# A change to a kernel

A Trainium2 kernel in raw Bass. Each change is traced through the code before it is run; then its result is given, and at the end why.

## The inputs

From the reference program:

~~~python
kernel_name = 'mk_xattn_ffn_d2_seqx_r8_5f4de2'
~~~

The reference program's inputs, by name, type and shape:

~~~text
x: float32 [4, 512, 128]
ctx_1024: float32 [4, 77, 128]
L0_xattn_w_sim: float32 [384]
L0_xattn_b_sim: float32 [1]
L0_xattn_W_qv: float32 [512, 128]
L0_xattn_b_qv: float32 [128]
L0_ffn_Wqkv: float32 [6, 128, 3072]
L0_ffn_q_scale: float32 [6, 64]
L0_ffn_k_scale: float32 [6, 64]
L0_ffn_Wo: float32 [6, 1024, 128]
L0_ffn_ln_g: float32 [6, 128]
L0_ffn_ln_b: float32 [6, 128]
L0_ffn_W1: float32 [6, 128, 682]
L0_ffn_b1: float32 [6, 682]
L0_ffn_W2: float32 [6, 341, 128]
L0_ffn_b2: float32 [6, 128]
L1_xattn_Wq: float32 [128, 128]
L1_xattn_Wkv: float32 [16, 128]
L1_xattn_Wc: float32 [128, 128]
L1_ffn_centroids: float32 [8, 128]
L1_ffn_ln_g: float32 [8, 128]
L1_ffn_ln_b: float32 [8, 128]
L1_ffn_w1: float32 [8, 128, 512]
L1_ffn_b1: float32 [8, 512]
L1_ffn_w2: float32 [8, 512, 128]
L1_ffn_b2: float32 [8, 128]
~~~

## The kernel

This version passes the check below. Parts that the changes do not touch are left out, as marked.

~~~python
from contextlib import ExitStack
import numpy as np
import concourse.bass as bass
from concourse import mybir
fp32 = mybir.dt.float32
bf16 = mybir.dt.bfloat16
u32 = mybir.dt.uint32
i32 = mybir.dt.int32
ALU = mybir.AluOpType
ACT = mybir.ActivationFunctionType
AX = mybir.AxisListType
P = 128
B = 4
TILES = 4
NT = B * TILES
# ... lines 16 to 22 left out
WIN = 32
# ... lines 24 to 31 left out
EXPERTS = 8
FF = 512
FCH = FF // P
C_IDENT = 0
C_ONES = C_IDENT + P
C_ROW0 = C_ONES + P
C_BAND = C_ROW0 + P
C_IOTA = C_BAND + 2 * LOOK
# ... lines 40 to 68 left out
class Memory:
    def __init__(self, nc, ctx, part):
        self.nc, self.ctx, self.part, self.sems = nc, ctx, part, []
    def sb(self, name, shape, dt=fp32):
        return self.ctx.enter_context(self.nc.sbuf_tensor(f"{self.part}_{name}", shape, dt))
    def bank(self, name):
        return self.ctx.enter_context(self.nc.psum_tensor(f"{self.part}_bank_{name}", [P, 512], fp32))
    def sem(self, name):
        s = self.ctx.enter_context(self.nc.semaphore(f"{self.part}_{name}"))
        self.sems.append(s)
        return s
# ... lines 80 to 85 left out
def wait(eng, sem, value):
    if isinstance(value, int) and value <= 0:
        return
    eng.wait_ge(sem, value)
# ... lines 90 to 93 left out
def split(a, inner):
    return a.rearrange("p (a b) -> p a b", b=inner)
def repeat_mid(a, n):
    return a.rearrange("p (o c) -> p o c", o=1).to_broadcast([a.shape[0], n, a.shape[1]])
def repeat_last(a, n):
    return a.rearrange("p (h o) -> p h o", o=1).to_broadcast([a.shape[0], a.shape[1], n])
def cross_attention(nc, const, X, XS, load_next, ctx_h, w_sim, b_sim, W_qv, b_qv, x_h, const_h):
    with ExitStack() as es:
# ... lines 102 to 152 left out
        ones = const[:, C_ONES:C_ONES + P]
        NIN = 6
        with nc.Block() as block:
# ... lines 156 to 170 left out
            def _(pool):
                nc.gpsimd.memset(mhalf[:, :], -0.5).then_inc(half_set, 1)
                pool.wait_ge(half_set, 1)
                def first(b):
# ... lines 175 to 200 left out
            def _(act):
# ... lines 202 to 218 left out
                def weights(b):
                    act.wait_ge(max_neg, b + 1)
                    nc.scalar.activation(bw[:, b, :], nm[:, b, :], ACT.Exp, bias=nmx[:, b:b + 1], scale=-1.0,
                                         accum_out=bsum[:, b:b + 1]).then_inc(batt, 1)
# ... lines 223 to 462 left out
HALF = P // 2
# ... lines 464 to 546 left out
        at = (l % 2) * W_ALL + start
# ... lines 548 to 553 left out
class Front:
    def __init__(self, wts):
        used = 0
# ... lines 557 to 561 left out
        at = {}
# ... lines 563 to 581 left out
def windowed_layers(nc, const, X, XS, wts, front, ctx_h, Wq, Wkv, Wc, cent, const_h, sorted_h, Wqkv, q_scale, k_scale, Wo, ln_g, ln_b, W1, b1, W2, b2):
    with ExitStack() as es:
# ... lines 584 to 610 left out
        total = m.sb("sum", [P, 2, 8])
# ... lines 612 to 650 left out
        def weights(layer, start, n):
            at = (layer % 2) * W_ALL + start
            return wts[:, at:at + n]
# ... lines 654 to 657 left out
        homes, used = {}, 0
# ... lines 659 to 667 left out
        with nc.Block() as block:
# ... lines 669 to 720 left out
            def _(pool):
# ... lines 722 to 726 left out
                def table(l):
# ... lines 728 to 941 left out
            def _(dve):
# ... lines 943 to 946 left out
                for r in range(2):
                    rows = slice(r * HALF, r * HALF + WIN)
# ... lines 949 to 1011 left out
                def hidden(j, c):
                    w = chunk(c)
                    if j == 0 and c == 0:
                        dve.wait_ge(ffn_in, 16 * NF)
                    dve.wait_ge(up_full, 6 * j + HCH + c + 1)
                    dve.wait_ge(gelu_done, HCH * j + c + 1)
                    nc.vector.scalar_tensor_tensor(hid[0:w, c, :], bk_proj[(HCH + c) % 2][0:w, :],
                                                   b1T[0:w, j // B, c:c + 1], hid[0:w, c, :],
                                                   ALU.add, ALU.mult).then_inc(hid_done, 1)
# ... lines 1021 to 1121 left out
            def _(pe):
# ... lines 1123 to 1159 left out
                def scores(u):
# ... lines 1161 to 1167 left out
                    for c in range(4):
                        for r in range(2):
                            rows, to = slice(r * HALF, (r + 1) * HALF), slice(c * WIN, (c + 1) * WIN)
# ... lines 1171 to 1173 left out
                    for q in range(2):
                        for w in range(TILES):
                            at = q * 256 + (w % 2) * 128 + (w // 2) * LOOK
                            for c in range(4):
                                for r in range(2):
                                    rows, to = slice(r * HALF, (r + 1) * HALF), slice(c * WIN, (c + 1) * WIN)
# ... lines 1180 to 1191 left out
                def pv(u):
# ... lines 1193 to 1199 left out
                    for w in range(2):
                        for p in range(PAIRS):
                            for r in range(2):
                                rows = slice(r * HALF, (r + 1) * HALF)
# ... lines 1204 to 1311 left out
                def first_counts():
                    bank, one = home("f_counts", TURNS - 2), front.one
                    take(bank, fn_done, 1)
                    ones, row0 = const[:, C_ONES:C_ONES + P], const[:, C_ROW0:C_ROW0 + P]
# ... lines 1316 to 1365 left out
BLOCKS = NT + EXPERTS - 1
REGION = EXPERTS * NT + EXPERTS - 1
ROW = 2 * P + 2
# ... lines 1369 to 1374 stand in the diff
        xv, sv = X[:, :], XS[:, :]
        wqT, wcT, cT, mk, mkd, own = front.wqT, front.wcT, front.cT, front.mk, front.mkd, front.own
# ... lines 1377 to 1406 left out
        gb = m.sb("ln_g", [EXPERTS, P])
        bb = m.sb("ln_b", [EXPERTS, P])
        b1s = m.sb("b1", [EXPERTS, FF])
# ... lines 1410 to 1420 left out
        rows = m.sb("token_rows", [P, NT, ROW])
# ... lines 1422 to 1426 left out
        cum = m.sb("tokens_before", [P, NT + 1, EXPERTS])
        ranks = m.sb("ranks", [P, TILES, EXPERTS])
        ex = m.sb("exp", [P, NT])
        ex1 = m.sb("exp1", [P, NT])
# ... lines 1431 to 1441 stand in the diff
        idf = m.sb("block_expert_f", [P, BLOCKS])
        ids = m.sb("block_expert", [P, BLOCKS], i32)
        place = m.sb("block_place", [P, BLOCKS], i32)
        row = m.sb("rows", [P, NT, EXPERTS])
# ... lines 1446 to 1448 left out
        oh = m.sb("block_onehot", [EXPERTS, BLOCKS])
        colv = m.sb("block_columns", [P, 2 + FCH, BLOCKS])
        xin = m.sb("sorted_in", [P, BLOCKS, ROW])
# ... lines 1452 to 1456 left out
        bk_l = [m.bank(f"logits{n}") for n in range(4)]
        bk_t = [m.bank("turned0"), m.bank("turned1")]
        bk_o, bk_y = m.bank("attended"), m.bank("out")
        bk_p = bk_l[3]
        bk_in, bk_h = [bk_l[0], bk_l[1], bk_y], [[bk_l[2], bk_t[0]], [bk_t[1], bk_o]]
        names = ("half_set", "x_done", "st_done", "stats_", "ve_done",
                 "rstd_", "normed_", "piece_full", "piece_done", "q_done", "top_done",
                 "pick_done", "pickf_done", "one_done", "pres_done", "mks_done", "mk0_done",
                 "mkp_done", "mkd_done", "kbd_done", "v_done", "low_set", "nm_set", "lg_full",
                 "lmax_done", "max_full", "max_done", "pt_full", "pt_done", "ov_full", "ov_done", "ot_full", "ri_done", "o_done",
                 "o2_full", "o2_done", "y_full", "y_done")
        (half_set, x_done, st_done, stats, ve_done,
         rstd, normed, piece_full, piece_done, q_done, top_done,
         pick_done, pickf_done, one_done, pres_done, mks_done, mk0_done,
         mkp_done, mkd_done, kbd_done, v_done, low_set, nm_set, lg_full,
         lmax_done, max_full, max_done, pT_full, pT_done, ov_full, ov_done, ot_full, ri_done, o_done,
         o2_full, o2_done, y_full, y_done) = [m.sem(n) for n in names]
        names = ("table_in", "up_in", "e_in", "cum_set", "rst_done", "rstats_", "rve_done", "rrstd_", "z_done", "rst2_done",
# ... lines 1475 to 1486 stand in the diff
        ident = const[:, C_IDENT:C_IDENT + P]
        ones = const[:, C_ONES:C_ONES + P]
        row0 = const[:, C_ROW0:C_ROW0 + P]
        iota = const[:, C_IOTA:C_IOTA + 80]
        upper, tokens = extra[:, 0:P], extra[:, P:P + NT]
        sorted_rows = sorted_h.rearrange("(i p) d -> p i d", p=P)
        out_rows = out_h.rearrange("b s d -> (b s) d")
        scale = float(np.float32(1.0) / np.sqrt(XDH).astype(np.float32))
        half = P // 2
        sides = (slice(0, half), slice(half, P))
        maxes = (slice(half, half + SIDE), slice(0, SIDE))
# ... lines 1498 to 1501 left out
        first = [lot.start for lot in LOTS]
        size = [len(lot) for lot in LOTS]
        LAST = NT + 4
# ... lines 1505 to 1507 left out
        ready = [lot.stop + 1 for lot in LOTS]
        def route(u, after):
            return [k for k in range(len(LOTS)) if ready[k] + after == u]
        pieces = []
        before, where = [], {}
        for u in range(LAST + 2):
# ... lines 1514 to 1521 stand in the diff
        nth = {p: n + 1 for n, p in enumerate(pieces)}
        def bank_in(i):
# ... lines 1524 to 1528 left out
        def tiles_of(a, k):
            return a[:, first[k] * P:(first[k] + size[k]) * P]
        with nc.Block() as block:
            @block.sync
            def _(sp):
                sp.dma_start(extra[:, :], const_h[:, C_BEFORE:C_BEFORE + P + NT]).then_inc(up_in, 16)
                sp.dma_start(gb[:, :], ln_g).then_inc(table_in, 16)
                sp.dma_start(bb[:, :], ln_b).then_inc(table_in, 16)
                sp.dma_start(b1s[:, :], b1).then_inc(table_in, 16)
                sp.dma_start(b2w[:, :, :], b2.rearrange("(o e) n -> o e n", o=1).to_broadcast([P, EXPERTS, P])).then_inc(table_in, 16)
                for e in range(EXPERTS):
                    sp.dma_start(w1s[:, e, :], w1[e, :, :]).then_inc(e_in, 16)
                    sp.dma_start(split(w2s[:, e, :], P), w2[e, :, :].rearrange("(f p) n -> p f n", p=P)).then_inc(e_in, 16)
# ... lines 1542 to 1548 stand in the diff
            def _(pool):
                nc.gpsimd.memset(mhalf[:, :], -0.5).then_inc(half_set, 1)
                pool.wait_ge(half_set, 1)
# ... lines 1552 to 1556 left out
                def by_head(b):
# ... lines 1558 to 1560 left out
                    for a in range(2):
                        last = nc.gpsimd.tensor_tensor(out=kbd[:, b % 2, a, :, :], in0=repeat_mid(mkd[:, a, :], SIDE),
                                                       in1=repeat_last(own[:, a, :], CTX), op=ALU.mult)
                    last.then_inc(kbd_done, 1)
                def route_first(k):
# ... lines 1566 to 1569 left out
                    nc.gpsimd.tensor_tensor(out=rrs[:, at], in0=rve[:, at], in1=mhalf[:, 0:size[k]], op=ALU.pow).then_inc(rrstd, 1)
                def route_second(k):
# ... lines 1572 to 1575 left out
                    nc.gpsimd.tensor_tensor(out=rrs2[:, at], in0=rve2[:, at], in1=mhalf[:, 0:size[k]], op=ALU.pow).then_inc(rrstd2, 1)
                def row_parts(k):
# ... lines 1578 to 1582 left out
                    for u in LOTS[k]:
                        last = nc.gpsimd.tensor_scalar(rows[:, u, 0:P], cols(sv, u * P, P), rmv2[:, u, 0:1], rrs2[:, u:u + 1],
                                                       ALU.subtract, ALU.mult)
                    last.then_inc(xn_done, 1)
                def scatter(k, part=slice(None)):
                    pool.wait_ge(token_done, 1)
                    if k < LATE:
                        pool.wait_ge(sum_done, k + 1)
                        pool.wait_ge(xn_done, k + 1)
                    else:
                        pool.wait_ge(late_sum_done, k - LATE + 1)
                        pool.wait_ge(late_xn_done, k - LATE + 1)
                    pool.wait_ge(alpha_done, k + 1)
# ... lines 1596 to 1602 stand in the diff
                    pool.indirect_dma_start(out_rows, bass.IndirectOffsetOnAxis(ap=xin[:, i, 2 * P + 1:ROW].bitcast(u32), axis=0),
                                            y[:, i % 4, :], None, bounds_check=NT * P - 1, oob_is_err=False).then_inc(stored[i % 4], 16)
# ... lines 1605 to 1609 left out
                nc.gpsimd.memset(cum[:, 0, :], 0.0).then_inc(cum_set, 1)
                pool.wait_ge(up_in, 16)
                nc.gpsimd.tensor_copy(rows[:, :, 2 * P + 1].bitcast(u32), tokens).then_inc(token_done, 1)
                for u in range(LAST + 2):
# ... lines 1614 to 1639 left out
                for n in range(4):
                    pool.wait_ge(stored[n], 16 * len(range(n, BLOCKS, 4)))
            @block.scalar
            def _(act):
                def normed_t(b):
                    act.wait_ge(piece_full, nth["normed", b])
                    nc.scalar.activation(zT[:, :], bk_p[:, :], ACT.Copy).then_inc(piece_done, 1)
                def queries(b):
                    act.wait_ge(piece_full, nth["queries", b])
                    act.wait_ge(low_set, 2)
                    nc.scalar.activation(queries_of(b), bk_p[:, :], ACT.Copy).then_inc(q_done, 1)
                    nc.scalar.activation(stack(0, b)[sides[0], :], bk_p[sides[0], :], ACT.Copy)
                    nc.scalar.activation(stack(1, b)[sides[1], :], bk_p[sides[1], :], ACT.Copy).then_inc(piece_done, 1)
                def scores(b):
                    act.wait_ge(piece_full, nth["scores", b])
                    wait(act, pick_done, b - 1)
                    nc.scalar.activation(sc[:, :], bk_p[:, 0:TILES * CTX], ACT.Copy).then_inc(piece_done, 1)
                def counts(b):
                    act.wait_ge(piece_full, nth["counts", b])
                    wait(act, mkd_done, b - 1)
                    nc.scalar.activation(cs[:, :], bk_p[:, :], ACT.Copy).then_inc(piece_done, 1)
                def route_t(k):
                    act.wait_ge(piece_full, nth["route", k])
                    nc.scalar.activation(rzT[:, 0:size[k] * P], bk_p[:, 0:size[k] * P], ACT.Copy).then_inc(piece_done, 1)
                def affinity(k):
                    act.wait_ge(piece_full, nth["affine", k])
                    wait(act, rpick_done, k)
                    nc.scalar.activation(aff[:, 0:size[k], :], split(bk_p[:, 0:size[k] * EXPERTS], EXPERTS), ACT.Copy).then_inc(piece_done, 1)
# ... lines 1668 to 1671 left out
                def ranked(k):
                    act.wait_ge(piece_full, nth["rank", k])
                    wait(act, row_done, k)
                    nc.scalar.activation(ranks[:, 0:size[k], :], split(bk_p[:, 0:size[k] * EXPERTS], EXPERTS), ACT.Copy).then_inc(piece_done, 1)
                def highest(u):
                    b, t = u // TILES, u % TILES
                    act.wait_ge(max_full, u + 1)
                    for a in range(2):
                        last = nc.scalar.activation(stack(a, b)[maxes[a], t * P:(t + 1) * P], bk_l[0][maxes[a], 384:384 + P], ACT.Copy)
                    last.then_inc(max_done, 1)
                def probs_t(u, q):
                    act.wait_ge(pT_full, 4 * u + q + 1)
                    wait(act, ov_full, u - 1)
                    nc.scalar.activation(pT[:, u % 2, q, :], bk_t[q % 2][0:CTX, :], ACT.Exp).then_inc(pT_done, 1)
                def attended(u):
                    act.wait_ge(ov_full, u + 1)
                    wait(act, ot_full, u)
                    nc.scalar.activation(oc[:, :], bk_o[:, :], ACT.Copy).then_inc(ov_done, 1)
                def attended_tt(u):
                    act.wait_ge(o2_full, u + 1)
                    wait(act, y_full, u)
                    nc.scalar.activation(oT[:, :], bk_y[:, 0:P], ACT.Copy).then_inc(o2_done, 1)
# ... lines 1694 to 1700 stand in the diff
                                         ACT.Copy).then_inc(ow_done, 1)
# ... lines 1702 to 1708 stand in the diff
                    last.then_inc(ra_done, 1)
                highest(0)
                for u in range(LAST + 2):
# ... lines 1712 to 1738 left out
                        route_t(k)
                    if u + 1 < NT:
# ... lines 1741 to 1750 stand in the diff
                            weights(i + 2)
            @block.vector
            def _(dve):
# ... lines 1754 to 1764 left out
                def normalise(b):
                    dve.wait_ge(rstd, b)
                    dve.wait_ge(stats, b)
                    if b >= 3:
                        dve.wait_ge(piece_full, nth["normed", b - 2])
# ... lines 1770 to 1773 left out
                def best(b):
                    dve.wait_ge(piece_done, nth["scores", b])
# ... lines 1776 to 1785 left out
                    if b > 1:
                        dve.wait_ge(piece_full, nth["counts", b - 1])
                    nc.vector.tensor_tensor(one[:, :, :], repeat_mid(iota[:, 0:CTX], TILES), repeat_last(pickf[:, :], CTX),
                                            ALU.is_equal).then_inc(one_done, 1)
                def keys(b):
                    dve.wait_ge(piece_done, nth["counts", b])
# ... lines 1792 to 1829 left out
                def route_stats(k):
                    dve.wait_ge(y_done, first[k] + size[k])
# ... lines 1832 to 1854 left out
                def route_best(k):
                    at = slice(first[k], first[k] + size[k])
                    dve.wait_ge(piece_done, nth["affine", k])
# ... lines 1858 to 1861 left out
                    for n, u in enumerate(LOTS[k]):
# ... lines 1863 to 1867 left out
                    nc.vector.tensor_tensor(rone[:, at, :], repeat_mid(iota[:, 0:EXPERTS], size[k]), repeat_last(rpickf[:, at], EXPERTS),
                                            ALU.is_equal).then_inc(rone_done, 1)
                    dve.wait_ge(rone_done, k + 1)
                    for u in LOTS[k]:
                        if u == 0:
                            dve.wait_ge(cum_set, 1)
                        wait(dve, cum_done, u)
                        nc.vector.tensor_tensor(cum[:, u + 1, :], cum[:, u, :], rone[:, u, :], ALU.add).then_inc(cum_done, 1)
# ... lines 1876 to 1882 stand in the diff
                    dve.wait_ge(row_done, k + 1)
                    nc.vector.tensor_tensor(rowm[:, at, :], row[:, at, :], rone[:, at, :], ALU.mult).then_inc(rowm_done, 1)
                    dve.wait_ge(exp1_done, k + 1)
                    nc.vector.reciprocal(rows[:, at, 2 * P], ex1[:, at]).then_inc(alpha_done, 1)
                    dve.wait_ge(rowm_done, k + 1)
                    nc.vector.tensor_reduce(posf[:, at], rowm[:, at, :], AX.X, ALU.add).then_inc(posf_done, 1)
                    dve.wait_ge(posf_done, k + 1)
                    nc.vector.tensor_copy(pos[:, at], posf[:, at]).then_inc(pos_done, 1)
                def row_parts(k):
                    at = slice(first[k], first[k] + size[k])
                    dve.wait_ge(z_done, k + 1)
                    nc.vector.tensor_tensor(rows[:, at, P:2 * P], split(tiles_of(xv, k), P), split(tiles_of(sv, k), P),
                                            ALU.add).then_inc(late_sum_done, 1)
                    dve.wait_ge(rrstd2, k + 1)
                    for u in LOTS[k]:
# ... lines 1898 to 1936 stand in the diff
                    dve.wait_ge(h_full, i + 1)
                    wait(dve, r_full, i - 2)
                    for f in range(2, FCH):
                        last = nc.vector.tensor_scalar(hT[:, i % 3, f * P:(f + 1) * P], bk_h[i % 2][1][:, (f - 2) * P:(f - 1) * P],
                                                       colv[:, 2 + f, i:i + 1], 0.0, ALU.add, ALU.max)
                    last.then_inc(rb_done, 1)
# ... lines 1943 to 1949 stand in the diff
                        dve.wait_ge(stored[i % 4], 16 * (i // 4))
                    nc.vector.scalar_tensor_tensor(y[:, i % 4, :], b2w[:, bass.ds(e, 1), :].rearrange("p o n -> p (o n)"),
                                                   xin[:, i, 2 * P:2 * P + 1], xin[:, i, P:2 * P], ALU.mult, ALU.add).then_inc(pre_done, 1)
                def result(i):
                    dve.wait_ge(r_full, i + 1)
                    dve.wait_ge(pre_done, i + 1)
                    nc.vector.scalar_tensor_tensor(y[:, i % 4, :], bank_out(i)[:, 0:P], xin[:, i, 2 * P:2 * P + 1], y[:, i % 4, :],
                                                   ALU.mult, ALU.add).then_inc(r_done, 1)
# ... lines 1958 to 1963 stand in the diff
                highest(0)
                normalise(1)
                for u in range(LAST + 2):
                    b, t = u // TILES, u % TILES
                    if u + 1 < NT:
                        highest(u + 1)
                    if 2 <= u < NT + 2:
# ... lines 1971 to 1976 stand in the diff
                        keys(b + 1)
                    for k in route(u, 3):
# ... lines 1979 to 1981 left out
                    for k in route(u, 2):
                        if k >= LATE:
                            row_parts(k)
                        route_best(k)
# ... lines 1986 to 2006 stand in the diff
                    if t == 1 and b + 2 < B:
                        statistics(b + 2)
# ... lines 2009 to 2011 left out
            def _(pe):
                def piece_bank(kind, b):
                    wait(pe, piece_done, nth[kind, b] - 1)
                    if (kind, b) in where:
                        pe.wait_ge(lmax_done, 4 * min(where[kind, b] + 2, NT))
                def normed_t(b):
# ... lines 2018 to 2021 left out
                    last.then_inc(piece_full, 1)
                def queries(b):
                    piece_bank("queries", b)
                    pe.wait_ge(piece_done, nth["normed", b])
                    nc.tensor.matmul(bk_p[:, :], wqT[:, :], zT[:, :], start=True, stop=True).then_inc(piece_full, 1)
                def scores(b):
# ... lines 2028 to 2032 left out
                    last.then_inc(piece_full, 1)
                def counts(b):
# ... lines 2035 to 2042 left out
                    last.then_inc(piece_full, 1)
                def route_t(k):
# ... lines 2045 to 2048 left out
                    last.then_inc(piece_full, 1)
# ... lines 2050 to 2065 left out
                def logits(u):
# ... lines 2067 to 2070 left out
                    for g in (0, 2, 1, 3):
# ... lines 2072 to 2074 left out
                        if g == 3:
                            wait(pe, piece_done, before[max(u - 1, 0)])
# ... lines 2077 to 2079 left out
                def highest(u):
                    pe.wait_ge(lmax_done, 4 * u + 4)
                    nc.tensor.transpose(bk_l[0][:, 384:384 + P], nm[:, u % 2, :], ident).then_inc(max_full, 1)
                def probs_t(u, q):
# ... lines 2084 to 2086 left out
                    wait(pe, pT_done, 4 * u + q - 1)
# ... lines 2088 to 2092 left out
                def attended(u):
                    pe.wait_ge(pT_done, 4 * u + 4)
                    wait(pe, ov_done, u)
# ... lines 2096 to 2099 left out
                def by_token(u):
                    pe.wait_ge(ov_done, u + 1)
                    wait(pe, y_done, u)
# ... lines 2103 to 2109 left out
                    pe.wait_ge(o2_done, u + 1)
                    nc.tensor.matmul(bk_y[:, P:2 * P], oT[:, :], wcT[:, :], start=True, stop=True).then_inc(y_full, 1)
                def total():
# ... lines 2113 to 2130 stand in the diff
                    pe.wait_ge(ow_done, i + 1)
                    wait(pe, ra_done, i - 1)
                    wait(pe, rb_done, i - 1)
                    for f in range(FCH):
                        last = nc.tensor.matmul(bk_h[i % 2][f // 2][:, (f % 2) * P:(f % 2 + 1) * P],
                                                ow[:, i % 2, f * P:(f + 1) * P], xT[:, i % 2, :], start=True, stop=True)
                    last.then_inc(h_full, 1)
                def result(i):
# ... lines 2139 to 2145 stand in the diff
                                                start=(f == 0), stop=(f == FCH - 1))
                    last.then_inc(r_full, 1)
                logits(0)
                highest(0)
                for u in range(LAST + 2):
# ... lines 2151 to 2181 left out
                    if u + 1 < NT:
                        highest(u + 1)
                    if u < NT:
# ... lines 2185 to 2209 stand in the diff
        X = es.enter_context(nc.sbuf_tensor("residual", [P, NT * P], fp32))
        XS = es.enter_context(nc.sbuf_tensor("stream", [P, NT * P], fp32))
        const = es.enter_context(nc.sbuf_tensor("const_tables", [P, C_ALL], fp32))
        wts = es.enter_context(nc.sbuf_tensor("layer_weights", [P, 2 * W_ALL], fp32))
        ffn = {n: a["L0_ffn_" + n] for n in ("Wqkv", "q_scale", "k_scale", "Wo", "ln_g", "ln_b", "W1", "b1", "W2", "b2")}
        def load_first(sp, sem):
            load_layer(nc, sp, wts, 0, sem, ffn["Wqkv"], ffn["Wo"], ffn["W1"], ffn["W2"])
        cross_attention(nc, const, X, XS, load_first, a["ctx_1024"], a["L0_xattn_w_sim"], a["L0_xattn_b_sim"], a["L0_xattn_W_qv"],
                        a["L0_xattn_b_qv"], a["x"], a["constants"])
        front = Front(wts)
        windowed_layers(nc, const, X, XS, wts, front, a["ctx_1024"], a["L1_xattn_Wq"], a["L1_xattn_Wkv"], a["L1_xattn_Wc"],
                        a["L1_ffn_centroids"], a["constants"], sorted_h, *ffn.values())
        gathered_mixture(nc, const, X, XS, wts, front, a["constants"],
# ... lines 2223 to 2239 left out
~~~

## The check

Each version is built for the chip and then run in the instruction-level simulator with its race detector on. The run must end, and the outputs must be finite and agree with the reference within bounds. A version can fail by a data race, a semaphore race, a deadlock, NaN or inf, wrong values, a read of memory that it has not written, or a refusal by the build. The simulator fills memory that was never written with NaN and refuses most reads of bytes that still belong to an earlier tile. The race detector takes semaphore waits and drains, with what follows from them, as order. Queue order serves between TensorE's matmuls and transposes, except in the row-tile case below; on another engine it does not order a compute instruction's write after an earlier compute instruction's read, whatever the distance. It also counts as data races, when nothing orders them, two engines on one PSUM bank and 32-partition quadrant, reads included; two matmuls from different row tiles of one tiling mode into one bank and quadrant; and two Pool instructions in which different Q7 cores both read or both write the same 16 partitions, the cores being counted from each operand's start partition. A wait on an engine's compute instruction covers its earlier compute instructions. Most reads of SBUF or PSUM bytes last written under another tensor's name are refused, padding included.

## Change 1, to the kernel above

~~~diff
--- before.py
+++ after.py
@@ -1369,6 +1369,8 @@
 NOWHERE = 2 * NT * P
 LOTS = [range(0, 4), range(4, 8), range(8, 12), range(12, 14), range(14, 16)]
 LATE = 3
+EARLY = 4
+assert LOTS[LATE].start * P - EXPERTS * (P - 1) > (EARLY - 1) * P
 def gathered_mixture(nc, const, X, XS, wts, front, const_h, ln_g, ln_b, w1, b1, w2, b2, sorted_h, out_h):
     with ExitStack() as es:
         m = Memory(nc, es, "c")
@@ -1431,11 +1433,18 @@
         homes = m.sb("expert_rows", [P, EXPERTS])
         edges = m.sb("block_edges", [P, NT])
         upto = m.sb("expert_up_to", [P, EXPERTS, EXPERTS])
-        over = m.sb("count_over", [P, EXPERTS, NT])
-        nblk = m.sb("blocks_of", [P, EXPERTS])
-        left = m.sb("blocks_left", [P, EXPERTS])
-        part = m.sb("blocks_up_to", [P, EXPERTS, EXPERTS])
-        ends = m.sb("block_ends", [P, EXPERTS])
+        over = m.sb("count_over", [P, 2, EXPERTS, NT])
+        full_edges = m.sb("full_block_edges", [P, NT])
+        nblk = m.sb("blocks_of", [P, 2, EXPERTS])
+        nall = m.sb("blocks_of_all", [P, EXPERTS])
+        left = m.sb("blocks_left", [P, 2, EXPERTS])
+        taken = m.sb("blocks_taken_up_to", [P, 1 + EXPERTS])
+        used = m.sb("blocks_taken", [P, EXPERTS + 1])
+        shift = m.sb("blocks_taken_shift", [P, EXPERTS])
+        keep = m.sb("blocks_kept", [P, EXPERTS])
+        rest_places = m.sb("rest_places", [P, BLOCKS - EARLY])
+        part = m.sb("blocks_up_to", [P, 2, EXPERTS, EXPERTS])
+        ends = m.sb("block_ends", [P, 2, EXPERTS])
         ended = m.sb("ended", [P, BLOCKS, EXPERTS])
         skips = m.sb("skipped_each", [P, BLOCKS, EXPERTS])
         skip = m.sb("skipped", [P, BLOCKS])
@@ -1475,12 +1484,12 @@
                  "rstats2_", "rve2_done", "rrstd2_", "xn_done", "rtop_done", "rpick_done", "rpickf_done", "rone_done", "cum_done",
                  "exp_done", "exp1_done", "alpha_done", "sum_done", "token_done", "late_sum_done", "tables_done", "pre_done",
                  "nblk_done", "part_done", "ends_done", "left_done", "ended_done", "idf_done", "ids_done", "skips_done",
-                 "skip_done", "place_done", "row_done", "rowm_done", "posf_done", "pos_done", "oh_done", "late_xn_done", "scattered", "x_full", "xt_done", "ow_done", "h_full", "ra_done", "rb_done", "r_full", "r_done")
+                 "skip_done", "over_done", "nall_done", "early_full", "early_done", "taken_set", "taken_done", "used_done", "shift_done", "keep_done", "rest_done", "place_done", "row_done", "rowm_done", "posf_done", "pos_done", "oh_done", "late_xn_done", "scattered", "late_scattered", "x_full", "xt_done", "ow_done", "h_full", "ra_done", "rb_done", "r_full", "r_done")
         (table_in, up_in, e_in, cum_set, rst_done, rstats, rve_done, rrstd, z_done, rst2_done,
          rstats2, rve2_done, rrstd2, xn_done, rtop_done, rpick_done, rpickf_done, rone_done, cum_done,
          exp_done, exp1_done, alpha_done, sum_done, token_done, late_sum_done, tables_done, pre_done,
          nblk_done, part_done, ends_done, left_done, ended_done, idf_done, ids_done, skips_done,
-         skip_done, place_done, row_done, rowm_done, posf_done, pos_done, oh_done, late_xn_done, scattered, x_full, xT_done, ow_done, h_full, ra_done, rb_done, r_full, r_done) = [m.sem(n) for n in names]
+         skip_done, over_done, nall_done, early_full, early_done, taken_set, taken_done, used_done, shift_done, keep_done, rest_done, place_done, row_done, rowm_done, posf_done, pos_done, oh_done, late_xn_done, scattered, late_scattered, x_full, xT_done, ow_done, h_full, ra_done, rb_done, r_full, r_done) = [m.sem(n) for n in names]
         x_in = [m.sem(f"x_in{i}") for i in range(BLOCKS)]
         stored = [m.sem(f"stored{n}") for n in range(4)]
         m.clear_sems()
@@ -1514,8 +1523,7 @@
             before.append(len(pieces))
             mine = [p for p in fronts(u) if p[1] < B]
             mine += [("rank", k) for k in route(u, 3)] + [("affine", k) for k in route(u, 2)] + [("route", k) for k in route(u, 1)]
-            mine += [("total", 0)] if u == LAST else []
-            mine += [("columns", 0)] if u == LAST + 1 else []
+            mine += [("total", 0), ("columns", 0)] if u == LAST else []
             for p in mine:
                 where[p] = u
             pieces += mine
@@ -1542,7 +1550,10 @@
                 for i in range(BLOCKS):
                     if i == 0:
                         sp.wait_ge(place_done, 1)
-                        sp.wait_ge(scattered, 16 * NT)
+                        sp.wait_ge(scattered, 16 * first[LATE])
+                    if i == EARLY:
+                        sp.wait_ge(place_done, 2)
+                        sp.wait_ge(late_scattered, 16 * (NT - first[LATE]))
                     at = sp.value_load(place[0:1, i:i + 1], min_val=0, max_val=REGION - 1)
                     sp.dma_start(xin[:, i:i + 1, :], sorted_rows[:, bass.ds(at, 1), :]).then_inc(x_in[i], 16)
             @block.gpsimd
@@ -1596,7 +1607,7 @@
                     pool.wait_ge(pos_done, k + 1)
                     for u in LOTS[k][part]:
                         pool.indirect_dma_start(sorted_h[:, :], bass.IndirectOffsetOnAxis(ap=pos[:, u:u + 1], axis=0),
-                                                rows[:, u, :], None).then_inc(scattered, 16)
+                                                rows[:, u, :], None).then_inc(scattered if k < LATE else late_scattered, 16)
                 def store(i):
                     pool.wait_ge(x_in[i], 16)
                     pool.wait_ge(r_done, i + 1)
@@ -1694,7 +1705,7 @@
                 def weights(i):
                     if i == 0:
                         act.wait_ge(e_in, 16 * 2 * EXPERTS)
-                    act.wait_ge(ids_done, 1)
+                    act.wait_ge(ids_done, 1 if i < EARLY else 2)
                     e = act.value_load(ids[0:1, i:i + 1], min_val=0, max_val=EXPERTS - 1)
                     wait(act, h_full, i - 1)
                     nc.scalar.activation(ow[:, i % 2, :], w1s[:, bass.ds(e, 1), :].rearrange("p o n -> p (o n)"),
@@ -1702,7 +1713,10 @@
                 def rectified(i):
                     act.wait_ge(h_full, i + 1)
                     wait(act, r_full, i - 2)
-                    act.wait_ge(piece_done, nth["columns", 0])
+                    if i < EARLY:
+                        act.wait_ge(early_done, 1)
+                    else:
+                        act.wait_ge(piece_done, nth["columns", 0])
                     for f in range(2):
                         last = nc.scalar.activation(hT[:, i % 3, f * P:(f + 1) * P], bk_h[i % 2][0][:, f * P:(f + 1) * P], ACT.Relu,
                                                     bias=colv[:, 2 + f, i:i + 1])
@@ -1741,10 +1755,18 @@
                         highest(u + 1)
                     if u < NT:
                         probs_t(u, 3)
-                    for i in range(BLOCKS + 1 if u == LAST + 1 else 0):
-                        if i == 0:
-                            weights(0)
-                            weights(1)
+                    if u == ready[LATE - 1] + 4:
+                        weights(0)
+                        weights(1)
+                    if u == LAST:
+                        for i in range(EARLY):
+                            rectified(i)
+                            if i + 2 < EARLY:
+                                weights(i + 2)
+                    for i in range(EARLY, BLOCKS + 1 if u == LAST + 1 else 0):
+                        if i == EARLY:
+                            weights(i)
+                            weights(i + 1)
                         if i < BLOCKS:
                             rectified(i)
                         if i + 2 < BLOCKS:
@@ -1876,7 +1898,7 @@
                 def route_places(k):
                     at = slice(first[k], first[k] + size[k])
                     dve.wait_ge(piece_done, nth["rank", k])
-                    dve.wait_ge(tables_done, 3)
+                    dve.wait_ge(tables_done, 4)
                     nc.vector.tensor_tensor(row[:, at, :], ranks[:, 0:size[k], :], repeat_mid(homes[:, :], size[k]), ALU.add).then_inc(row_done, 1)
                     dve.wait_ge(exp_done, k + 1)
                     nc.vector.tensor_scalar(ex1[:, at], ex[:, at], 1.0, None, ALU.add).then_inc(exp1_done, 1)
@@ -1898,39 +1920,77 @@
                         last = nc.vector.tensor_scalar(rows[:, u, 0:P], cols(sv, u * P, P), rmv2[:, u, 0:1], rrs2[:, u:u + 1],
                                                        ALU.subtract, ALU.mult)
                     last.then_inc(late_xn_done, 1)
-                def total():
-                    dve.wait_ge(piece_full, nth["total", 0])
-                    dve.wait_ge(tables_done, 3)
-                    nc.vector.tensor_tensor(over[:, :, :], repeat_last(bk_p[:, 0:EXPERTS], NT), repeat_mid(edges[:, :], EXPERTS),
-                                            ALU.is_gt).then_inc(piece_done, 1)
-                    dve.wait_ge(piece_done, nth["total", 0])
-                    nc.vector.tensor_reduce(nblk[:, :], over[:, :, :], AX.X, ALU.add).then_inc(nblk_done, 1)
-                    dve.wait_ge(nblk_done, 1)
-                    nc.vector.tensor_tensor(part[:, :, :], upto[:, :, :], repeat_mid(nblk[:, :], EXPERTS), ALU.mult).then_inc(part_done, 1)
-                    nc.vector.tensor_scalar(left[:, :], nblk[:, :], -1.0, float(NT), ALU.mult, ALU.add).then_inc(left_done, 1)
-                    dve.wait_ge(part_done, 1)
-                    nc.vector.tensor_reduce(ends[:, :], part[:, :, :], AX.X, ALU.add).then_inc(ends_done, 1)
+                def counted(n):
+                    if n:
+                        dve.wait_ge(piece_full, nth["total", 0])
+                        dve.wait_ge(tables_done, 4)
+                        nc.vector.tensor_tensor(over[:, 1, :, :], repeat_last(bk_p[:, 0:EXPERTS], NT), repeat_mid(edges[:, :], EXPERTS),
+                                                ALU.is_gt).then_inc(piece_done, 1)
+                        dve.wait_ge(piece_done, nth["total", 0])
+                        nc.vector.tensor_reduce(nall[:, :], over[:, 1, :, :], AX.X, ALU.add).then_inc(nall_done, 1)
+                        dve.wait_ge(nall_done, 1)
+                        dve.wait_ge(used_done, 1)
+                        nc.vector.tensor_tensor(nblk[:, 1, :], nall[:, :], used[:, 0:EXPERTS], ALU.subtract).then_inc(nblk_done, 1)
+                    else:
+                        dve.wait_ge(early_full, 1)
+                        dve.wait_ge(tables_done, 4)
+                        nc.vector.tensor_tensor(over[:, 0, :, :], repeat_last(bk_l[1][:, 0:EXPERTS], NT), repeat_mid(full_edges[:, :], EXPERTS),
+                                                ALU.is_gt).then_inc(over_done, 1)
+                        dve.wait_ge(over_done, 1)
+                        nc.vector.tensor_reduce(nblk[:, 0, :], over[:, 0, :, :], AX.X, ALU.add).then_inc(nblk_done, 1)
+                    dve.wait_ge(nblk_done, n + 1)
+                    nc.vector.tensor_tensor(part[:, n, :, :], upto[:, :, :], repeat_mid(nblk[:, n, :], EXPERTS), ALU.mult).then_inc(part_done, 1)
+                    if n:
+                        dve.wait_ge(keep_done, 1)
+                        nc.vector.tensor_tensor(left[:, 1, :], keep[:, :], nblk[:, 1, :], ALU.subtract).then_inc(left_done, 1)
+                    else:
+                        nc.vector.tensor_scalar(left[:, 0, :], nblk[:, 0, :], -1.0, float(NT), ALU.mult, ALU.add).then_inc(left_done, 1)
+                    dve.wait_ge(part_done, n + 1)
+                    nc.vector.tensor_reduce(ends[:, n, :], part[:, n, :, :], AX.X, ALU.add).then_inc(ends_done, 1)
+                def placed(n):
+                    at = (slice(0, EARLY), slice(EARLY, BLOCKS))[n]
+                    size = at.stop - at.start
+                    dve.wait_ge(ends_done, n + 1)
+                    nc.vector.tensor_tensor(ended[:, at, :], repeat_mid(ends[:, n, :], size), repeat_last(iota[:, 0:size], EXPERTS),
+                                            ALU.is_le).then_inc(ended_done, 1)
+                    dve.wait_ge(ended_done, n + 1)
+                    dve.wait_ge(left_done, n + 1)
+                    nc.vector.tensor_tensor(skips[:, at, :], ended[:, at, :], repeat_mid(left[:, n, :], size), ALU.mult).then_inc(skips_done, 1)
+                    nc.vector.tensor_reduce(idf[:, at], ended[:, at, :], AX.X, ALU.add).then_inc(idf_done, 1)
+                    dve.wait_ge(skips_done, n + 1)
+                    nc.vector.tensor_reduce(skip[:, at], skips[:, at, :], AX.X, ALU.add).then_inc(skip_done, 1)
+                    dve.wait_ge(idf_done, n + 1)
+                    nc.vector.tensor_scalar(oh[:, at], idf[0:EXPERTS, at], tokens[0:EXPERTS, 0:1], None, ALU.is_equal).then_inc(oh_done, 1)
+                    dve.wait_ge(skip_done, n + 1)
+                    if n:
+                        dve.wait_ge(rest_done, 1)
+                    nc.vector.tensor_tensor(place[:, at], skip[:, at], (rest_places if n else iota)[:, 0:size], ALU.add).then_inc(place_done, 1)
+                    nc.vector.tensor_scalar(ids[:, at], idf[:, at], float(EXPERTS - 1), None, ALU.min).then_inc(ids_done, 1)
+                def took():
+                    dve.wait_ge(taken_set, 2)
                     dve.wait_ge(ends_done, 1)
-                    nc.vector.tensor_tensor(ended[:, :, :], repeat_mid(ends[:, :], BLOCKS), repeat_last(iota[:, 0:BLOCKS], EXPERTS),
-                                            ALU.is_le).then_inc(ended_done, 1)
-                    dve.wait_ge(ended_done, 1)
-                    dve.wait_ge(left_done, 1)
-                    nc.vector.tensor_tensor(skips[:, :, :], ended[:, :, :], repeat_mid(left[:, :], BLOCKS), ALU.mult).then_inc(skips_done, 1)
-                    nc.vector.tensor_reduce(idf[:, :], ended[:, :, :], AX.X, ALU.add).then_inc(idf_done, 1)
-                    dve.wait_ge(skips_done, 1)
-                    nc.vector.tensor_reduce(skip[:, :], skips[:, :, :], AX.X, ALU.add).then_inc(skip_done, 1)
-                    dve.wait_ge(idf_done, 1)
-                    nc.vector.tensor_scalar(oh[:, :], idf[0:EXPERTS, :], tokens[0:EXPERTS, 0:1], None, ALU.is_equal).then_inc(oh_done, 1)
-                    dve.wait_ge(skip_done, 1)
-                    nc.vector.tensor_tensor(place[:, :], skip[:, :], iota[:, 0:BLOCKS], ALU.add).then_inc(place_done, 1)
-                    nc.vector.tensor_scalar(ids[:, :], idf[:, :], float(EXPERTS - 1), None, ALU.min).then_inc(ids_done, 1)
+                    nc.vector.tensor_scalar(taken[:, 1:1 + EXPERTS], ends[:, 0, :], float(EARLY), None, ALU.min).then_inc(taken_done, 1)
+                    dve.wait_ge(taken_done, 1)
+                    nc.vector.tensor_tensor(used[:, 0:EXPERTS], taken[:, 1:1 + EXPERTS], taken[:, 0:EXPERTS], ALU.subtract).then_inc(used_done, 1)
+                    dve.wait_ge(used_done, 1)
+                    nc.vector.tensor_tensor(shift[:, :], used[:, 1:1 + EXPERTS], used[:, 0:EXPERTS], ALU.subtract).then_inc(shift_done, 1)
+                    nc.vector.tensor_scalar(rest_places[:, :], iota[:, 0:BLOCKS - EARLY], used[:, 0:1], None, ALU.add).then_inc(rest_done, 1)
+                    dve.wait_ge(shift_done, 1)
+                    nc.vector.tensor_scalar(keep[:, :], shift[:, :], float(NT), None, ALU.add).then_inc(keep_done, 1)
                 def block_columns():
                     dve.wait_ge(piece_full, nth["columns", 0])
-                    nc.vector.tensor_copy(colv[:, :, :], split(bk_p[:, 0:(2 + FCH) * BLOCKS], BLOCKS)).then_inc(piece_done, 1)
+                    n = BLOCKS - EARLY
+                    nc.vector.tensor_copy(colv[:, :, EARLY:BLOCKS], split(bk_p[:, 0:(2 + FCH) * n], n)).then_inc(piece_done, 1)
+                def early_columns():
+                    dve.wait_ge(early_full, 2)
+                    nc.vector.tensor_copy(colv[:, :, 0:EARLY], split(bk_l[2][:, 0:(2 + FCH) * EARLY], EARLY)).then_inc(early_done, 1)
                 def scaled(i):
                     dve.wait_ge(x_full, i + 1)
                     wait(dve, h_full, i - 1)
-                    dve.wait_ge(piece_done, nth["columns", 0])
+                    if i < EARLY:
+                        dve.wait_ge(early_done, 1)
+                    else:
+                        dve.wait_ge(piece_done, nth["columns", 0])
                     nc.vector.tensor_scalar(xT[:, i % 2, :], bank_in(i)[:, 0:P], colv[:, 0, i:i + 1], colv[:, 1, i:i + 1],
                                             ALU.mult, ALU.add).then_inc(xT_done, 1)
                 def rectified(i):
@@ -1943,7 +2003,7 @@
                 def biased(i):
                     if i == 0:
                         dve.wait_ge(table_in, 64)
-                    dve.wait_ge(ids_done, 1)
+                    dve.wait_ge(ids_done, 1 if i < EARLY else 2)
                     e = dve.value_load(ids[0:1, i:i + 1], min_val=0, max_val=EXPERTS - 1)
                     dve.wait_ge(x_in[i], 16)
                     if i >= 4:
@@ -1958,6 +2018,9 @@
                 stream(1)
                 statistics(1)
                 nc.vector.tensor_scalar(edges[:, :], iota[:, 0:NT], float(P), None, ALU.mult).then_inc(tables_done, 1)
+                nc.vector.tensor_scalar(full_edges[:, :], iota[:, 0:NT], float(P), float(P - 1), ALU.mult, ALU.add).then_inc(tables_done, 1)
+                nc.vector.memset(taken[:, 0:1], 0.0).then_inc(taken_set, 1)
+                nc.vector.memset(used[:, EXPERTS:EXPERTS + 1], 0.0).then_inc(taken_set, 1)
                 nc.vector.tensor_tensor(upto[:, :, :], repeat_last(iota[:, 0:EXPERTS], EXPERTS), repeat_mid(iota[:, 0:EXPERTS], EXPERTS),
                                         ALU.is_ge).then_inc(tables_done, 1)
                 nc.vector.tensor_scalar(homes[:, :], iota[:, 0:EXPERTS], float(NT * P), None, ALU.mult).then_inc(tables_done, 1)
@@ -1971,6 +2034,9 @@
                         residual(u - 2)
                     for k in route(u, 0):
                         route_stats(k)
+                    if u == ready[LATE - 1] + 4:
+                        placed(0)
+                        took()
                     if t == 1 and b + 1 < B:
                         best(b + 1)
                     if t == 2 and b + 1 < B:
@@ -1986,21 +2052,37 @@
                     for k in route(u, 1):
                         route_normalise(k)
                         route_stats2(k)
+                    if u == ready[LATE - 1] + 3:
+                        counted(0)
+                    if u == LAST - 1:
+                        early_columns()
                     if u == LAST:
-                        total()
-                    if u == LAST + 1:
-                        block_columns()
-                    for i in range(BLOCKS + 1 if u == LAST + 1 else 0):
-                        if i == 0:
-                            scaled(0)
-                            scaled(1)
+                        scaled(0)
+                        scaled(1)
+                        counted(1)
+                        placed(1)
+                        for i in range(EARLY + 1):
+                            if i < EARLY:
+                                rectified(i)
+                            if i + 2 < EARLY:
+                                scaled(i + 2)
+                            if i < EARLY:
+                                biased(i)
+                            if i == EARLY - 1:
+                                block_columns()
+                            if i:
+                                result(i - 1)
+                    for i in range(EARLY, BLOCKS + 1 if u == LAST + 1 else 0):
+                        if i == EARLY:
+                            scaled(i)
+                            scaled(i + 1)
                         if i < BLOCKS:
                             rectified(i)
                         if i + 2 < BLOCKS:
                             scaled(i + 2)
                         if i < BLOCKS:
                             biased(i)
-                        if i:
+                        if i > EARLY:
                             result(i - 1)
                     if t == 0 and b + 2 < B:
                         stream(b + 2)
@@ -2113,18 +2195,27 @@
                     piece_bank("total", 0)
                     pe.wait_ge(cum_done, NT)
                     nc.tensor.matmul(bk_p[:, 0:EXPERTS], ones, cum[:, NT, :], start=True, stop=True).then_inc(piece_full, 1)
+                def early_total():
+                    pe.wait_ge(lmax_done, 4 * NT)
+                    pe.wait_ge(cum_done, first[LATE])
+                    nc.tensor.matmul(bk_l[1][:, 0:EXPERTS], ones, cum[:, first[LATE], :], start=True, stop=True).then_inc(early_full, 1)
+                def columns_of(bank, at):
+                    n = at.stop - at.start
+                    pe.wait_ge(table_in, 64)
+                    for c, table in enumerate([gb[:, :], bb[:, :]] + [b1s[:, f * P:(f + 1) * P] for f in range(FCH)]):
+                        last = nc.tensor.matmul(bank[:, c * n:(c + 1) * n], table, oh[:, at], start=True, stop=True)
+                    return last
+                def early_columns():
+                    pe.wait_ge(oh_done, 1)
+                    columns_of(bk_l[2], slice(0, EARLY)).then_inc(early_full, 1)
                 def block_columns():
                     piece_bank("columns", 0)
-                    pe.wait_ge(table_in, 64)
-                    pe.wait_ge(oh_done, 1)
-                    n = BLOCKS
-                    for c, table in enumerate([gb[:, :], bb[:, :]] + [b1s[:, f * P:(f + 1) * P] for f in range(FCH)]):
-                        last = nc.tensor.matmul(bk_p[:, c * n:(c + 1) * n], table, oh[:, :], start=True, stop=True)
-                    last.then_inc(piece_full, 1)
+                    pe.wait_ge(oh_done, 2)
+                    columns_of(bk_p, slice(EARLY, BLOCKS)).then_inc(piece_full, 1)
                 def entered(i):
                     pe.wait_ge(x_in[i], 16)
                     wait(pe, xT_done, i - 1)
-                    wait(pe, r_done, i - 4)
+                    wait(pe, r_done, i - 1 if EARLY <= i < EARLY + 2 else i - 4)
                     nc.tensor.transpose(bank_in(i)[:, 0:P], xin[:, i, 0:P], ident).then_inc(x_full, 1)
                 def hidden(i):
                     pe.wait_ge(xT_done, i + 1)
@@ -2139,7 +2230,7 @@
                     e = pe.value_load(ids[0:1, i:i + 1], min_val=0, max_val=EXPERTS - 1)
                     pe.wait_ge(ra_done, i + 1)
                     pe.wait_ge(rb_done, i + 1)
-                    pe.wait_ge(xT_done, min(i + 3, BLOCKS))
+                    pe.wait_ge(xT_done, min(i + 3, EARLY if i < EARLY else BLOCKS))
                     w = w2s[:, bass.ds(e, 1), :].rearrange("p o n -> p (o n)")
                     for f in range(FCH):
                         last = nc.tensor.matmul(bank_out(i)[:, 0:P], hT[:, i % 3, f * P:(f + 1) * P], w[:, f * P:(f + 1) * P],
@@ -2185,25 +2276,40 @@
                         probs_t(u, 3)
                     if 1 <= u <= NT:
                         attended_tt(u - 1)
+                    if u == ready[LATE - 1] + 3:
+                        early_total()
+                    if u == ready[LATE - 1] + 4:
+                        early_columns()
                     if u == LAST:
                         total()
-                    if u == LAST + 1:
-                        block_columns()
-                    for i in range(BLOCKS + 1 if u == LAST + 1 else 0):
-                        if i == 0:
-                            pe.wait_ge(ids_done, 1)
-                            pe.wait_ge(e_in, 16 * 2 * EXPERTS)
-                            pe.wait_ge(pT_done, 4 * NT)
-                            pe.wait_ge(ov_done, NT)
-                            pe.wait_ge(y_done, NT)
-                            entered(0)
-                            entered(1)
-                            hidden(0)
+                        pe.wait_ge(ids_done, 1)
+                        pe.wait_ge(e_in, 16 * 2 * EXPERTS)
+                        pe.wait_ge(pT_done, 4 * NT)
+                        pe.wait_ge(ov_done, NT)
+                        pe.wait_ge(y_done, NT)
+                        entered(0)
+                        entered(1)
+                        hidden(0)
+                        for i in range(EARLY + 1):
+                            if i + 1 < EARLY:
+                                hidden(i + 1)
+                            if i + 2 < EARLY:
+                                entered(i + 2)
+                            if i == EARLY - 1:
+                                block_columns()
+                            if i:
+                                result(i - 1)
+                    for i in range(EARLY, BLOCKS + 1 if u == LAST + 1 else 0):
+                        if i == EARLY:
+                            pe.wait_ge(ids_done, 2)
+                            entered(i)
+                            entered(i + 1)
+                            hidden(i)
                         if i + 1 < BLOCKS:
                             hidden(i + 1)
                         if i + 2 < BLOCKS:
                             entered(i + 2)
-                        if i:
+                        if i > EARLY:
                             result(i - 1)
 def program(nc, a, sorted_h, out_h):
     with ExitStack() as es:
~~~

### Trace

1. The diff, in order.
- `EARLY = 4` and an assert on `LOTS[LATE].start`.
- `over`, `nblk`, `left`, `part` and `ends` gain a dimension of 2. New: `full_edges`, `nall`, `taken`, `used`, `shift`, `keep`, `rest_places`.
- Eleven new semaphores.
- Pieces "total" and "columns" both move to u == LAST (20).
- SP: blocks 0-3 wait on `place_done` 1 and `scattered` 192; block 4 waits on `place_done` 2 and `late_scattered` 64.
- Pool: the scatter's semaphore is split by `k < LATE`.
- ACT: `weights(0)`, `weights(1)` at u=17; `rectified(0..3)` at u=20; the rest at u=21.
- DVE: `counted`, `placed`, `took`, `early_columns`, split loops, `tables_done` 4.
- PE: `early_total` into `bk_l[1]`, `early_columns` into `bk_l[2]`, split loops, changed waits in `entered` and `result`.

2. Declarations. The string list and the unpacking list carry the new names in the same order, with `late_scattered` after `scattered` in both. The semaphores come to 38 + 63 + 23 + 4 = 128, of the 256 on the core, of which some are reserved. SBUF growth is between one and two KiB per partition; no total can be formed. `tables_done` is raised by `edges`, `full_edges`, `upto` and `homes`, four times, and every printed wait asks for 4.

3. Are four early blocks always complete? Twelve tiles hold 1536 tokens. At most 8*127 = 1016 lie outside full blocks, so 520 remain, hence at least 5 full blocks. `full_edges` is j*128+127 with `is_gt`, which counts floor(count/128). `cum[:, 12, :]` holds tiles 0-11, and PE waits on `cum_done` 12, whose 12th increment writes index 12. The early count is right.

4. Places of the remaining blocks. `taken` is min(ends, 4), and `used[e]` its difference. For expert e the wanted place is 16e + used[e] + j - ends1[e-1]. The code sums 16 + used[f+1] - used[f] - nblk1[f] over f < e and adds j + used[0]. The sum telescopes to the wanted value. With all eight ended, `used[8]` is the zero from the memset, and the place is 128 + j - total1. Since total1 is at least 16 - 4 = 12 and j at most 18, the largest place is 134 = REGION - 1. In bounds.

5. DVE chains. In `took`, `taken_set` 2 covers both memsets before column 0 and column 8 are read; `taken_done`, `used_done` and `shift_done` stand before each dependent read. `counted(1)` waits on `nall_done`, `used_done` and `keep_done`; `placed(1)` on `rest_done`, `left_done` 2 and `ends_done` 2. Is any new buffer rewritten after a read? Index n or slice `at` separates every pair, so no write-after-read exists. Local `size` in `placed` shadows the list only inside that function. The engine's scalar `used[:, 0:1]` is read after `used_done`; by the Trainium skill's vector page its DRAIN does not protect a same-engine read of what was just written.

6. Schedule. `ready` is [5, 9, 13, 15, 17], so the early steps fall on u = 16 and 17. PE `early_total` at u=16 needs `lmax_done` 64, whose last tile is 15, and `cum_done` 12, from DVE `route_best(2)` at u=15. DVE `counted(0)` at u=16 follows `route_normalise(3)`, which the PE route piece of u=16 needs. At u=17 DVE `placed(0)` depends only on its own earlier work; PE and ACT wait on it at the end of their u=17. No cycle.

7. Bank `bk_l[1]`: written by `early_total` after all logits are read, read by `counted(0)`. The next printed writer could be `entered(2)`; it waits on `x_in[2]`, whose DMA waited on `place_done` 1, which follows that read. Bank `bk_l[2]`: `early_columns` fills 24 columns after PE already waited for `lmax_done` 64. DVE copies it at u=19. `hidden(0)` writes the bank after `xT_done` 1, and `scaled(0)` waits on `early_done` 1. Both close.

8. u=20 by hand. PE: `total`, entered 0 and 1, hidden 0; i=0: hidden 1, entered 2; i=1: hidden 2, entered 3, result 0; i=2: hidden 3, result 1; i=3: columns, result 2; i=4: result 3. DVE: scaled 0 and 1, `counted(1)`, `placed(1)`; i=0: rectified 0, scaled 2; i=1: rectified 1, scaled 3, result 0; i=2: rectified 2, result 1; i=3: rectified 3, columns copy, result 2; then result 3. `hidden(2)` needs scaled 2, which needs `rectified(0)`, which needs `h_full` 1: present. `scaled(3)` needs `entered(3)`, issued before `result(0)`. PE columns needs `oh_done` 2 and the total's `piece_done`, both ahead of the DVE loop. `result(2)` waits `xT_done` min(5, 4) = 4, which is reached. ACT supplies weights 2 and 3 after rectified 0 and 1. It runs out.

9. Does leaving out `entered(4)` and `entered(5)` before results 2 and 3 lose a bank guard? The body of `bank_in` and `bank_out` is left out. The waits fit three rotating banks with result i in the bank of entered i+2. Result 3 would then reuse result 0's bank. `rb_done` 4 comes from DVE `rectified(3)`, issued after DVE `result(0)` and `result(1)`, and a wait on an engine's compute instruction covers its earlier compute instructions. Entered 4 would reuse result 2's bank and waits on `r_done` 3; entered 5 reuses result 3's and waits on `r_done` 4. Entered 6 waits on `r_done` 2, covering result 1. The `i - 1` form matches exactly.

10. Second phase. DVE scaled 4 needs `x_full` 5 and `h_full` 3; ACT weights 5 needs `h_full` 4; the last trip i=23 does only `result(22)`. Result 22 waits `xT_done` 23. `bk_p` goes from the total's read to columns through `piece_done`, 6*19 = 114 columns. `colv` columns 4-22 are written while ACT may read columns 0-3: different bytes. `ids`, `oh` and `place` are split likewise. `y[3]` is last used by result 3 without a reuse; biased 4 waits `stored[0]` 16.

11. DRAM. Early block loads may run beside late scatters to `sorted_h`. Early rows have ranks below floor(count12/128)*128, late rows have ranks of at least count12, so the bytes differ. The scatters already run unordered with each other on different rows through the same `sorted_h[:, :]`, which fits bytes compared by actual rows. The DMA page warns that two DMAs sharing one semaphore can fill each other's count; here both waits ask for the full sum (192 of 12 scatters, 64 of 4), and the late ones were given their own semaphore, so no early wait is met by a late increment.

12. Left out: Pool's schedule, and the declarations of `ow`, `xT`, `hT`, `w1s`. ACT now writes `ow` at u=17; an alias there cannot be judged from printed lines.

13. Weighing. No fault was met. The riskiest new access is the load of blocks 0-3 beside late scatters, closed by the assert and `sp.wait_ge(scattered, 16 * first[LATE])`; next is bank reuse in `entered(4)`, closed by `i - 1 if EARLY <= i < EARLY + 2`. The forecast is that the version passes.

Verdict before the run: it passes the check (chance of passing: 80 in 100).

### Result

The version passed the check.

## Why change 1 passed

A near version failed with a semaphore race:

~~~text
SemaphoreRace: Pool (I-37410) increments semaphore 213:c_scattered from 192 to 208 and is not ordered after SP (I-36928)'s wait for it >= 192, which can be met by Pool (I-37304) (incremented it to 16), Pool (I-37307) (incremented it to 32), Pool (I-37310) (incremented it to 48), Pool (I-37313) (incremented it to 64), Pool (I-37340) (incremented it to 80), Pool (I-37343) (incremented it to 96), Pool (I-37346) (incremented it to 112), Pool (I-37349) (incremented it to 128), Pool (I-37376) (incremented it to 144), Pool (I-37392) (incremented it to 160), Pool (I-37395) (incremented it to 176), Pool (I-37398) (incremented it to 192) and also by Pool (I-37307) (incremented it to 32), Pool (I-37310 [cut]
~~~

From that version to this one:

~~~diff
--- before.py
+++ after.py
@@ -1485,10 +1485,10 @@
                  "exp_done", "exp1_done", "alpha_done", "sum_done", "token_done", "late_sum_done", "tables_done", "pre_done",
                  "nblk_done", "part_done", "ends_done", "left_done", "ended_done", "idf_done", "ids_done", "skips_done",
-                 "skip_done", "over_done", "nall_done", "early_full", "early_done", "taken_set", "taken_done", "used_done", "shift_done", "keep_done", "rest_done", "place_done", "row_done", "rowm_done", "posf_done", "pos_done", "oh_done", "late_xn_done", "scattered", "x_full", "xt_done", "ow_done", "h_full", "ra_done", "rb_done", "r_full", "r_done")
+                 "skip_done", "over_done", "nall_done", "early_full", "early_done", "taken_set", "taken_done", "used_done", "shift_done", "keep_done", "rest_done", "place_done", "row_done", "rowm_done", "posf_done", "pos_done", "oh_done", "late_xn_done", "scattered", "late_scattered", "x_full", "xt_done", "ow_done", "h_full", "ra_done", "rb_done", "r_full", "r_done")
         (table_in, up_in, e_in, cum_set, rst_done, rstats, rve_done, rrstd, z_done, rst2_done,
          rstats2, rve2_done, rrstd2, xn_done, rtop_done, rpick_done, rpickf_done, rone_done, cum_done,
          exp_done, exp1_done, alpha_done, sum_done, token_done, late_sum_done, tables_done, pre_done,
          nblk_done, part_done, ends_done, left_done, ended_done, idf_done, ids_done, skips_done,
-         skip_done, over_done, nall_done, early_full, early_done, taken_set, taken_done, used_done, shift_done, keep_done, rest_done, place_done, row_done, rowm_done, posf_done, pos_done, oh_done, late_xn_done, scattered, x_full, xT_done, ow_done, h_full, ra_done, rb_done, r_full, r_done) = [m.sem(n) for n in names]
+         skip_done, over_done, nall_done, early_full, early_done, taken_set, taken_done, used_done, shift_done, keep_done, rest_done, place_done, row_done, rowm_done, posf_done, pos_done, oh_done, late_xn_done, scattered, late_scattered, x_full, xT_done, ow_done, h_full, ra_done, rb_done, r_full, r_done) = [m.sem(n) for n in names]
         x_in = [m.sem(f"x_in{i}") for i in range(BLOCKS)]
         stored = [m.sem(f"stored{n}") for n in range(4)]
@@ -1554,5 +1554,5 @@
                     if i == EARLY:
                         sp.wait_ge(place_done, 2)
-                        sp.wait_ge(scattered, 16 * NT)
+                        sp.wait_ge(late_scattered, 16 * (NT - first[LATE]))
                     at = sp.value_load(place[0:1, i:i + 1], min_val=0, max_val=REGION - 1)
                     sp.dma_start(xin[:, i:i + 1, :], sorted_rows[:, bass.ds(at, 1), :]).then_inc(x_in[i], 16)
@@ -1608,5 +1608,5 @@
                     for u in LOTS[k][part]:
                         pool.indirect_dma_start(sorted_h[:, :], bass.IndirectOffsetOnAxis(ap=pos[:, u:u + 1], axis=0),
-                                                rows[:, u, :], None).then_inc(scattered, 16)
+                                                rows[:, u, :], None).then_inc(scattered if k < LATE else late_scattered, 16)
                 def store(i):
                     pool.wait_ge(x_in[i], 16)
~~~

The easiest thing to break was the first row load, which SP now issues while scatters of lots 3 and 4 may still be pending. It waits `sp.wait_ge(scattered, 16 * first[LATE])`, 192, for the 12 scatters of tiles 0 to 11. In the near version all 16 scatters raised `scattered`. The message shows Pool (I-37410) taking it from 192 to 208 with no order after SP (I-36928)'s wait for 192, and that increment is not ordered after the increments which the wait counts either, so different increments could meet that wait.

The line that prevents this is `.then_inc(scattered if k < LATE else late_scattered, 16)`. Now `scattered` ends at 192, so the early wait needs every increment. Block 4 also waits for all 64 of `late_scattered`. The kernel before the change was safe with one semaphore because its only wait asked for the full `16 * NT`, 256.

The deciding rule is in the check's text and the message. The Trainium skill's DMA page gives the hardware ground: a DMA's 16 engines finish independently, so a later DMA's part increments can fill the count before an earlier one has landed. By that page the near version could load rows that their scatters had not yet written on a chip (not run).

The rows themselves do not clash: 1536 - 1016 = 520 tokens give at least five full blocks, so four early blocks contain only rows from tiles 0 to 11.

The trace in hindsight. The forecast was right. Step 11 decided it: it gave the late scatters "their own semaphore, so no early wait is met by a late increment", with 192 and 64 as full sums; step 3 supplied the full blocks. Two phrases are false. Step 1 says that the pieces "total" and "columns" both move to `u == LAST`; "total" was already there, and only "columns" moves, from `LAST + 1`. Step 10 says "y[3] is last used by result 3 without a reuse"; `biased(7)` writes slot 7 % 4 = 3 again, behind `stored[3]` at 16. The 128 semaphores, place 134 and 114 columns recount correctly. Step 9 inferred the bodies of `bank_in` and `bank_out`, which are left out, and step 12 left aliases and Pool's schedule open. The pass settles these for the simulator only.

To carry over. When a wait for all of a DMA semaphore's increments is split into an earlier wait for some of them, check whether later DMAs can raise the same semaphore before that wait is met; if they can, the groups need separate semaphores, or the later increments must be ordered after the wait or after the increments that it counts.
